# A change to a kernel

A Trainium2 kernel in raw Bass. Each change is traced through the code before it is run; then its result is given, and at the end why.

## The inputs

From the reference program:

~~~python
kernel_name = 'mk_conv_preact_d4_conv_nhwc768_17d6ec'
~~~

The reference program's inputs, by name, type and shape:

~~~text
x: float32 [2, 32, 32, 768]
L0_conv_w_qkv: float32 [1280, 768]
L0_conv_w_out: float32 [768, 768]
L1_conv_qkv_w: float32 [2304, 768]
L1_conv_qkv_b: float32 [2304]
L1_conv_proj_w: float32 [768, 768]
L1_conv_proj_b: float32 [768]
L1_conv_rel_pos_h: float32 [127, 64]
L1_conv_rel_pos_w: float32 [127, 64]
L2_conv_qkv_w: float32 [2304, 768]
L2_conv_qkv_b: float32 [2304]
L2_conv_proj_w: float32 [768, 768]
L2_conv_proj_b: float32 [768]
L3_conv_w_qkv: float32 [768, 2304]
L3_conv_b_qkv: float32 [2304]
L3_conv_w_proj: float32 [768, 768]
L3_conv_b_proj: float32 [768]
L3_conv_rel_pos_h: float32 [63, 64]
L3_conv_rel_pos_w: float32 [63, 64]
~~~

## The kernel

This version passes the check below. Parts that the changes do not touch are left out, as marked.

~~~python
from contextlib import ExitStack
import concourse.bass as bass
from concourse import mybir
F32 = mybir.dt.float32
F32R = mybir.dt.float32r
ALU = mybir.AluOpType
ACT = mybir.ActivationFunctionType
AX = mybir.AxisListType
P = 128
SIDE = 32
TOK = SIDE * SIDE
IMAGES = 2
C = 768
CH = C // P
D = 64
PAIRS = C // (2 * D)
KV_PAIRS0 = 2
GROUPS = 32
PER_GROUP = C // GROUPS
HALF = 512
QT = TOK // P
REL = 2 * SIDE - 1
RPL = 4
KSIZE = 7
GN_EPS = 1e-5
MASKED = -float(2.0 ** 60)
LAYERS = 4
def near(t):
    return max(t - 1, 0), min(t + 1, QT - 1) + 1
def steps(kind):
    if kind == 0:
        return [(kt, near(kt)[0] * P, near(kt)[1] * P) for kt in range(QT)]
    return [(kt, q, q + HALF) for kt in range(QT) for q in (0, HALF)]
def value_parts(kind, n):
    kt, lo, hi = steps(kind)[n]
    cuts = [(a, b) for a, b in ((lo, min(hi, HALF)), (max(lo, HALF), hi)) if a < b]
    before = steps(kind)[:n]
    return [(a, b, not any(s[1] < (a // HALF + 1) * HALF and s[2] > a // HALF * HALF for s in before))
            for a, b in cuts]
class Places:
    def __init__(self, maxima, round_q, shift, qf, divide, k, k_read, v, v_read, diag):
        self.maxima = maxima
        self.round_q = round_q
        self.shift = shift
        self.qf = qf
        self.divide = divide
        self.k, self.k_read = k, k_read
        self.v, self.v_read = v, v_read
        self.diag = diag
PLACES = (
    Places(maxima=(0, 1, 1, 2, 3, 3, 4, 5), round_q=6, shift=7, qf=3, divide=((2, 4, 5, 6), (2, 4, 5, 6)),
           k=(), k_read=(), v=(), v_read=(), diag=(3, 6)),
    Places(maxima=(0, 1, 3, 4, 6, 8, 10, 11), round_q=12, shift=14, qf=8, divide=((2, 5, 7, 9), (2, 5, 8, 9)),
           k=(2, 3, 5, 7, 9, 12), k_read=(6, 13), v=(2, 3, 5, 6, 7, 9, 10, 12), v_read=(7, 13), diag=(5, 12)),
)
PARTS = 8
KV = (KV_PAIRS0, PAIRS)
STEPS = (len(steps(0)), len(steps(1)))
HEADS = 2 * PAIRS
GN_STEPS = 15
RAISED = {
    "params_in": (16 * 2, 16 * 2), "mask_in": (32, 0),
    "wq_in0": (16 * 6, 16 * 10), "wq_in1": (16 * 6, 16 * 10),
    "wk_in": (16 * KV[0], 16 * KV[1]), "wv_in": (16 * KV[0], 16 * KV[1]),
    "x_in": (16 * 6, 16 * 6), "xe_in0": (16 * 3, 16 * 3), "xe_in1": (16 * 3, 16 * 3),
    "stored0": (16 * 3, 16 * 3), "stored1": (16 * 3, 16 * 3),
    "gn_dve": (GN_STEPS, GN_STEPS), "gn_pe": (4, 4), "gn_act": (1, 1), "xn_ready": (1, 1),
    "q_ps": (12, 12), "q_act0": (6, 6), "q_act1": (6, 6), "q_dve0": (6, 6), "q_dve1": (6, 6), "bk_ready": (1, 1),
    "relh_ps": (0, 16), "relw_ps": (0, 16), "relh_done": (0, 16), "relw_done": (0, 16),
    "k_ps": (2 * KV[0], 2 * KV[1]), "k_act": (2 * KV[0], 2 * KV[1]), "k_dve": (2 * KV[0], 2 * KV[1]),
    "v_ps": (2 * KV[0], 2 * KV[1]), "v_done": (2 * KV[0], 2 * KV[1]),
    "qr_ready": (HEADS, HEADS), "max_ps": (QT * HEADS, QT * HEADS), "max_done": (QT * HEADS, QT * HEADS),
    "diag_ready": (2 * HEADS, 2 * HEADS), "shift_ps": (2 * HEADS, 2 * HEADS), "shifted": (HEADS, HEADS),
    "score_ps": (HEADS * STEPS[0], HEADS * STEPS[1]), "exp_done": (HEADS * STEPS[0], HEADS * STEPS[1]),
    "value_ps": (HEADS * STEPS[0], HEADS * STEPS[1]), "o_act": (HEADS, HEADS), "o_dve": (HEADS, HEADS), "sum_act": (HEADS, HEADS),
    "qf_act": (HEADS, HEADS), "high_done": (HEADS * STEPS[0], HEADS * STEPS[1]),
    "low_done": (HEADS * STEPS[0], HEADS * STEPS[1]),
    "tallied": (HEADS * STEPS[0], HEADS * (STEPS[1] - 2)), "sum_ps": (HEADS, HEADS),
    "v_step": (4 * KV[0], 4 * KV[1]), "recip_done": (8 * PAIRS, 8 * PAIRS), "norm_done": (8 * PAIRS, 8 * PAIRS),
    "proj_ps": (12, 12), "added0": (6, 6), "added1": (6, 6),
}
LIFTED = {"pe": ("k_ps", "v_ps", "proj_ps", "shift_ps", "sum_ps"), "act": ("q_act0", "q_act1", "o_act", "sum_act", "stored0", "stored1"),
          "dve": ("q_dve0", "q_dve1", "v_done", "o_dve", "added0", "added1")}
START = {name: 1 for names in LIFTED.values() for name in names}
START["proj_ps"] = 3
NP = 4
NR = 3
GN_BESIDE = (5, 6, 7, 8)
ROOT_AT = 4
GN_AFTER = (1, 3, 5, 6, 7, 8, 9)
TALLIES = tuple(RAISED["tallied"][k] // HEADS for k in range(2))
class Unit:
    def __init__(self, kind, n, image, layer):
        self.kind, self.n, self.image, self.layer = kind, n, image, layer
    def at(self, name, local):
        first = START.get(name, 0) + (IMAGES * RAISED[name][0] if self.kind else 0)
        return self.n * RAISED[name][self.kind] + (local + first)
def build(nc, xT_in, wq_in, wk_in, wv_in, wo_in, params_in, bv_in, rel_in, onehot_in, mask_in,
          ident_in, ind_in, indT_in, out):
    with ExitStack() as ctx:
        def sb(name, shape, dt=F32):
            return ctx.enter_context(nc.sbuf_tensor(name, shape, dt))
        def ps(name):
            return ctx.enter_context(nc.psum_tensor(name, [P, 2, HALF], F32))
        xn = sb("xn", [P, CH, TOK])
        xe = sb("xe", [P, 2, TOK])
        relp = sb("relp", [P, PAIRS, TOK])
        qf = sb("qf", [P, 2, TOK])
        qo = sb("qo", [P, PAIRS, TOK])
        kop = sb("kop", [P, 2, 2, TOK])
        kr = sb("kr", [P, 2, 2, TOK], F32R)
        qr = sb("qr", [P, TOK], F32R)
# ... lines 113 to 118 left out
        diag = sb("diag", [P, 2, HALF], F32R)
# ... lines 120 to 122 left out
        par = sb("par", [P, 3, CH])
        bk8 = sb("bk8", [P, PAIRS])
# ... lines 125 to 141 left out
        maxb, scb, pvb, pjb = ps("maxb"), ps("scb"), ps("pvb"), ps("pjb")
        S = {name: ctx.enter_context(nc.semaphore(name)) for name in RAISED}
        const_in = ctx.enter_context(nc.semaphore("const_in"))
        const_done = ctx.enter_context(nc.semaphore("const_done"))
        copied = ctx.enter_context(nc.semaphore("copied"))
        passed = ctx.enter_context(nc.semaphore("passed"))
        block = ctx.enter_context(nc.Block())
        def rel_tables(slot):
            flat = wq[:, slot].rearrange("p c o -> p (c o)")[:, 0:2 * RPL * D]
            return flat.rearrange("p (a r k) -> p a r k", a=2, r=RPL)
        def raw(kind, s):
            _, lo, hi = steps(kind)[s]
            return tally[:, lo:hi] if kind and s < 2 else probs[:, s % NP, 0:hi - lo]
        def units(eng, body):
            with eng.Fori(0, IMAGES) as b:
                body(Unit(0, b, b, 0))
            with eng.Fori(0, LAYERS - 1) as layer:
                with eng.Fori(0, IMAGES) as b:
                    body(Unit(1, layer * IMAGES + b, b, layer + 1))
        def pairs_of(eng, body):
            body(0, 0, False, True)
            with eng.Fori(0, (PAIRS - 2) // 2) as i:
                body(i * 2 + 1, 1, True, True)
                body(i * 2 + 2, 0, True, True)
            body(PAIRS - 1, 1, True, False)
        def of_next(u):
            return lambda name, local: u.at(name, local + RAISED[name][u.kind])
        @block.sync
        def _(sp):
            for c in range(CH):
                sp.dma_start(xn[:, c, :], xT_in[c * P:(c + 1) * P, 0:TOK]).then_inc(S["x_in"], 16)
            for dst, src in ((ident[:], ident_in), (ind[:], ind_in), (indT[:], indT_in)):
                sp.dma_start(dst, src).then_inc(const_in, 16)
            for parity in range(2):
                for e in range(2):
                    sp.dma_start(kop[D:P, parity, e, :], onehot_in).then_inc(const_in, 16)
            def unit(u):
                for slot in range(2):
                    sp.wait_ge(S["proj_ps"], u.at("proj_ps", 2 * slot - 2))
                    sp.dma_start(wq[:, slot], wq_in[u.layer, slot]).then_inc(S[f"wq_in{slot}"], 16)
                for h in range(2):
# ... lines 183 to 193 left out
                def kv_weights(n):
                    sp.wait_ge(S["k_ps"], u.at("k_ps", n * 2))
                    sp.dma_start(wk[:], wk_in[u.layer, n]).then_inc(S["wk_in"], 16)
                    sp.wait_ge(S["v_ps"], u.at("v_ps", n * 2))
                    sp.dma_start(wv[:], wv_in[u.layer, n]).then_inc(S["wv_in"], 16)
# ... lines 199 to 206 left out
                with sp.Fori(1, KV[u.kind]) as n:
                    kv_weights(n)
                sp.wait_ge(S["k_ps"], u.at("k_ps", 2 * KV[u.kind]))
                sp.wait_ge(S["v_ps"], u.at("v_ps", 2 * KV[u.kind]))
                for h in range(2):
                    sp.wait_ge(S[f"stored{h}"], u.at(f"stored{h}", 0))
                sp.wait_ge(copied, 16 * CH)
                for c in range(CH):
                    sp.dma_start(xn[:, c, :], out[c * P:(c + 1) * P, bass.ds(u.image * -TOK + TOK, TOK)]) \
                        .then_inc(S["x_in"], 16)
                for c in range(CH):
                    slot = c % 2
                    if c < 2:
                        sp.wait_ge(*((S["relw_ps"], u.at("relw_ps", SIDE // 2)) if u.kind else
                                     (S["q_ps"], u.at("q_ps", 12))))
                    else:
                        sp.wait_ge(S["proj_ps"], u.at("proj_ps", 2 * c - 2))
                    sp.dma_start(wq[:, slot], wo_in[u.layer, c]).then_inc(S[f"wq_in{slot}"], 16)
                    sp.wait_ge(S[f"stored{slot}"], u.at(f"stored{slot}", 16 * (c // 2)))
# ... lines 226 to 228 left out
            for slot in range(2):
                sp.wait_ge(S[f"stored{slot}"], START[f"stored{slot}"] + 16 * 3 * LAYERS * IMAGES)
            sp.wait_ge(S["x_in"], 16 * 6 * (LAYERS * IMAGES + 1))
        @block.tensor
        def _(pe):
# ... lines 234 to 237 left out
            def gather(at, rhs, step):
                pe.wait_ge(S["gn_dve"], at("gn_dve", step))
                for c in range(CH):
                    mm = pe.matmul(maxb[0:GROUPS, 0, 0:1], ind[:, c, :], rhs(c), start=(c == 0), stop=(c == CH - 1))
                mm.then_inc(S["gn_pe"], 1)
            def spread(at, base, step):
                pe.wait_ge(S["gn_dve"], at("gn_dve", step))
                for c in range(CH):
                    mm = pe.matmul(maxb[:, 1, c:c + 1], indT[:, c * P:(c + 1) * P], gsum[:, base:base + 1],
                                   start=True, stop=True)
                mm.then_inc(S["gn_pe"], 1)
            def norm(at, stage):
                if stage == 0:
                    gather(at, lambda c: mv[:, c, 0:1], 2)
                elif stage == 1:
                    spread(at, 0, 3)
                elif stage == 2:
                    gather(at, lambda c: dev[:, c:c + 1], 7)
                elif stage == 3:
                    spread(at, 1, 8)
            for stage in range(4):
                norm(Unit(0, 0, 0, 0).at, stage)
            def unit(u):
                pe.wait_ge(S["xn_ready"], u.at("xn_ready", 1))
                pe.sem_inc(passed, 1)
                def q_freed(h, n):
                    pe.wait_ge(S[f"q_act{h}"], u.at(f"q_act{h}", n))
                    pe.wait_ge(S[f"q_dve{h}"], u.at(f"q_dve{h}", n))
                with pe.Fori(0, PAIRS // 2) as i:
# ... lines 267 to 277 left out
                def k_products(n, first, end):
                    if first == 0:
                        pe.wait_ge(S["wk_in"], u.at("wk_in", n * 16 + 16))
                    for i in range(first, end):
                        h, c = divmod(i, CH)
                        mm = pe.matmul(pjb[:, h, :], wk[:, c, :], xn[:, c, h * HALF:(h + 1) * HALF],
                                       start=(c == 0), stop=(c == CH - 1))
                        if c == CH - 1:
                            mm.then_inc(S["k_ps"], 1)
                def v_tile(n, t, bank):
                    if t == 0:
                        pe.wait_ge(S["wv_in"], u.at("wv_in", n * 16 + 16))
                    for c in range(CH):
                        mm = pe.matmul(bank[:, t // 4, t % 4 * P:(t % 4 + 1) * P], xn[:, c, t * P:(t + 1) * P],
                                       wv[:, c, :], start=(c == 0), stop=(c == CH - 1))
                    if t % 4 == 3:
                        mm.then_inc(S["v_ps"], 1)
                def k_is_read(n):
                    pe.wait_ge(S["k_act"], u.at("k_act", n * 2 + 2))
                    pe.wait_ge(S["k_dve"], u.at("k_dve", n * 2 + 2))
                k_products(0, 0, 2 * CH)
                if u.kind == 0:
                    for t in range(QT):
                        v_tile(0, t, scb)
                    k_is_read(0)
                    k_products(1, 0, 2 * CH)
                    pe.wait_ge(S["v_done"], u.at("v_done", 2))
                    for t in range(QT):
                        v_tile(1, t, scb)
                    pe.wait_ge(S["v_done"], u.at("v_done", 4))
                    k_is_read(1)
                if u.kind:
                    rows = qo[:].rearrange("p n (h w) -> p n h w", w=SIDE)
                    for g in range(SIDE // 2):
# ... lines 312 to 314 left out
                        if g >= 2:
                            pe.wait_ge(S["relh_done"], u.at("relh_done", g - 1))
                        for i in range(2):
                            r = 2 * g + i
# ... lines 319 to 329 left out
                        mm.then_inc(S["relw_ps"], 1)
                    pe.wait_ge(S["relh_done"], u.at("relh_done", 16))
                    pe.wait_ge(S["relw_done"], u.at("relw_done", 16))
                    pe.sem_inc(passed, 1)
                def max_tile(head, par, e, t):
                    if t == 0:
                        pe.wait_ge(S["qr_ready"], u.at("qr_ready", head + 1))
                    if u.kind == 0:
                        if t >= 2:
                            pe.wait_ge(S["max_done"], u.at("max_done", head * QT + (t - 1)))
                        lo, hi = near(t)
                        mm = pe.matmul(maxb[:, t % 2, 0:(hi - lo) * P], qr[:, t * P:(t + 1) * P],
                                       kr[:, par, e, lo * P:hi * P], start=True, stop=True)
                    else:
                        if t >= 1:
                            pe.wait_ge(S["max_done"], u.at("max_done", head * QT + t))
                        for h in range(2):
                            mm = pe.matmul(maxb[:, h, :], qr[:, t * P:(t + 1) * P],
                                           kr[:, par, e, h * HALF:(h + 1) * HALF], start=True, stop=True)
                    mm.then_inc(S["max_ps"], 1)
                def shift(head):
                    for h in range(2):
                        pe.wait_ge(S["diag_ready"], u.at("diag_ready", head * 2 + h + 1))
                        if h == 0:
                            pe.wait_ge(S["max_done"], u.at("max_done", head * QT + QT))
                        pe.matmul(maxb[:, h, :], ones_r[:], diag[:, h, :], start=True, stop=True) \
                            .then_inc(S["shift_ps"], 1)
                def values(head, par, e, n):
                    done = head * STEPS[u.kind] + n + 1
                    kt, lo, _ = steps(u.kind)[n]
                    for part, buf in (("high_done", high), ("low_done", low)):
                        pe.wait_ge(S[part], u.at(part, done))
                        if n == 0 and buf is high:
                            pe.wait_ge(S["o_act"], u.at("o_act", head))
                            pe.wait_ge(S["o_dve"], u.at("o_dve", head))
                        for a, b, first in value_parts(u.kind, n):
                            mm = pe.matmul(pvb[:, a // HALF, a % HALF:(b - 1) % HALF + 1],
                                           vop[:, par, kt, e].rearrange("p a d -> p (a d)"),
                                           buf[:, n % NR, a - lo:b - lo], start=first and buf is high, stop=True,
                                           skip_group_check=True)
                    mm.then_inc(S["value_ps"], 1)
                def row_sums(head):
                    pe.wait_ge(S["tallied"], u.at("tallied", (head + 1) * TALLIES[u.kind]))
                    pe.wait_ge(S["sum_act"], u.at("sum_act", head))
                    for h in range(2):
                        mm = pe.matmul(pjb[:, h, :], ones[:], tally[:, h * HALF:(h + 1) * HALF],
                                       start=True, stop=True)
                    mm.then_inc(S["sum_ps"], 1)
                def window(head, n, par, e, after):
                    at = PLACES[u.kind]
                    more = after or e == 0
                    pe.wait_ge(S["shifted"], u.at("shifted", head + 1))
                    pe.wait_ge(S["qf_act"], u.at("qf_act", head + 1))
                    for s, (kt, lo, hi) in enumerate(steps(u.kind)):
                        if s >= 2:
                            pe.wait_ge(S["high_done"], u.at("high_done", head * STEPS[u.kind] + (s - 1)))
                        pe.matmul(scb[:, s % 2, 0:hi - lo], kop[:, par, e, kt * P:(kt + 1) * P],
                                  qf[:, e, lo:hi], start=True, stop=True).then_inc(S["score_ps"], 1)
                        if s >= 2:
                            values(head, par, e, s - 2)
                        if more:
                            for t, place in enumerate(at.maxima):
                                if place == s:
                                    max_tile(head + 1, (1 - par) if e else par, 1 - e, t)
                            if s == at.shift:
                                shift(head + 1)
                        if after and e == 0 and s in at.k:
                            i = at.k.index(s)
                            if i == 0:
                                pe.wait_ge(S["sum_act"], u.at("sum_act", head))
                            k_products(n + 1, 2 * i, 2 * i + 2)
                        if after and e == 1 and s in at.v:
                            i = at.v.index(s)
                            if i == 0:
                                pe.wait_ge(S["sum_act"], u.at("sum_act", head))
                            v_tile(n + 1, i, pjb)
                    values(head, par, e, STEPS[u.kind] - 2)
                    values(head, par, e, STEPS[u.kind] - 1)
                    if u.kind and after:
                        if e == 0:
                            k_is_read(n + 1)
                        else:
                            pe.wait_ge(S["v_done"], u.at("v_done", (n + 1) * 2 + 2))
                    row_sums(head)
                def pair(n, par, before, after):
                    window(n * 2, n, par, 0, after)
                    window(n * 2 + 1, n, par, 1, after)
# ... lines 417 to 425 left out
                pairs_of(pe, pair)
                pe.wait_ge(S["sum_act"], u.at("sum_act", HEADS))
                of_q = RAISED["wq_in0"][u.kind] // 16 - 3
                def part(c, h, first, end):
                    bank = (pjb, scb)[c % 2]
                    for i in range(first, end):
                        mm = pe.matmul(bank[:, h, :], wq[:, c % 2, i, :], qo[:, i, h * HALF:(h + 1) * HALF],
                                       start=(i == 0), stop=(i == CH - 1))
                    if end == CH:
                        mm.then_inc(S["proj_ps"], 1)
                for c in range(CH):
                    pe.wait_ge(S[f"wq_in{c % 2}"], u.at(f"wq_in{c % 2}", 16 * (of_q + c // 2 + 1)))
                    if c == 0:
                        pe.wait_ge(S["norm_done"], u.at("norm_done", PARTS * (PAIRS - 1)))
                        for h in range(2):
                            part(c, h, 0, CH - 1)
                        pe.wait_ge(S["norm_done"], u.at("norm_done", PARTS * PAIRS))
                        for h in range(2):
                            part(c, h, CH - 1, CH)
# ... lines 445 to 449 left out
                        if 2 * c + h in GN_BESIDE:
                            norm(of_next(u), GN_BESIDE.index(2 * c + h))
                for h in range(2):
                    pe.wait_ge(S[f"added{h}"], u.at(f"added{h}", CH))
            units(pe, unit)
        @block.scalar
        def _(act):
            for name in LIFTED["act"]:
                act.sem_inc(S[name], START[name])
            for c in range(CH):
                act.dma_start(out[c * P:(c + 1) * P, :], xT_in[c * P:(c + 1) * P, :]).then_inc(copied, 16)
            def norm_root(at):
                act.wait_ge(S["gn_dve"], at("gn_dve", 9))
                act.activation(root[:], var[:], ACT.Sqrt).then_inc(S["gn_act"], 1)
            norm_root(Unit(0, 0, 0, 0).at)
            def unit(u):
                act.wait_ge(S["params_in"], u.at("params_in", RAISED["params_in"][u.kind]))
                with act.Fori(0, PAIRS) as p:
                    for h in range(2):
                        act.wait_ge(S["q_ps"], u.at("q_ps", p * 2 + h + 1))
                        act.sem_inc(passed, 1)
                        src, cols = pjb[0:D, h, :], slice(h * HALF, (h + 1) * HALF)
                        act.activation(qo[0:D, p, cols], src, ACT.Identity,
                                       bias=par[0:D, 0, bass.ds(p, 1)]).then_inc(S[f"q_act{h}"], 1)
                act.wait_ge(S["bk_ready"], u.at("bk_ready", 1))
                def k_read(n, par, h):
                    act.wait_ge(S["k_ps"], u.at("k_ps", n * 2 + h + 1))
                    act.sem_inc(passed, 1)
                    src, cols = pjb[0:D, h, :], slice(h * HALF, (h + 1) * HALF)
                    act.activation(kr[0:D, par, 0, cols], src, ACT.Identity, bias=bk8[0:D, bass.ds(n, 1)], scale=0.125)
                    act.activation(kop[0:D, par, 0, cols], src, ACT.Identity, bias=bk8[0:D, bass.ds(n, 1)],
                                   scale=0.125).then_inc(S["k_act"], 1)
                for n in range(2 if u.kind == 0 else 1):
                    for h in range(2):
                        k_read(n, n, h)
                if u.kind:
                    rows = relp[:].rearrange("r p (h w) -> r p h w", w=SIDE)
                    for g in range(SIDE // 2):
                        act.wait_ge(S["relh_ps"], u.at("relh_ps", g + 1))
                        for e in range(2):
                            src = scb[e * SIDE:(e + 1) * SIDE, g % 2, 0:2 * 192].rearrange(
                                "k (i p w) -> k i p w", i=2, w=SIDE)
                            dst = rows[e * D:e * D + SIDE, :, 2 * g:2 * g + 2, :].rearrange("k p i w -> k i p w")
                            a = act.activation(dst, src, ACT.Copy)
                        a.then_inc(S["relh_done"], 1)
                def query_operand(e, p):
                    act.sem_inc(passed, 1)
                    act.activation(qf[0:D, e, :], qo[e * D:(e + 1) * D, p, :], ACT.Copy)
                    act.activation(qf[D + SIDE:P, e, :], relp[e * D + SIDE:(e + 1) * D, p, :],
                                   ACT.Copy).then_inc(S["qf_act"], 1)
                for h in range(2):
                    act.wait_ge(S[f"q_dve{h}"], u.at(f"q_dve{h}", PAIRS))
                if u.kind:
                    act.wait_ge(S["relw_done"], u.at("relw_done", 16))
                else:
                    act.wait_ge(S["mask_in"], u.at("mask_in", 32))
                query_operand(0, 0)
                def window(head, n, par, e, after):
                    at = PLACES[u.kind]
                    for s, (kt, lo, hi) in enumerate(steps(u.kind)):
                        done = head * STEPS[u.kind] + s
                        act.wait_ge(S["score_ps"], u.at("score_ps", done + 1))
                        if s == 0:
                            act.wait_ge(S["sum_ps"], u.at("sum_ps", head))
                        if s >= NP + 2 * u.kind:
                            act.wait_ge(S["low_done"], u.at("low_done", done - (NP - 1)))
                            act.wait_ge(S["tallied"], u.at("tallied", head * TALLIES[u.kind]
                                                           + (s - (NP - 1) - 2 * u.kind)))
                        act.activation(raw(u.kind, s), scb[:, s % 2, 0:hi - lo], ACT.Exp) \
                            .then_inc(S["exp_done"], 1)
                        if s >= NR:
                            act.wait_ge(S["value_ps"], u.at("value_ps", done - (NR - 1)))
                        act.activation(high[:, s % NR, 0:hi - lo], scb[:, s % 2, 0:hi - lo],
                                       ACT.Exp).then_inc(S["high_done"], 1)
                        if s == at.qf and (after or e == 0):
                            query_operand(1 - e, n + e)
                        if after and e == 0 and s in at.k_read:
                            k_read(n + 1, 1 - par, at.k_read.index(s))
                    act.wait_ge(S["value_ps"], u.at("value_ps", (head + 1) * STEPS[u.kind]))
                    act.sem_inc(passed, 1)
                    act.activation(qo[e * D:(e + 1) * D, n, :].rearrange("p (a b) -> p a b", a=2),
                                   pvb[0:D, :, :], ACT.Copy).then_inc(S["o_act"], 1)
                    act.wait_ge(S["sum_ps"], u.at("sum_ps", head + 1))
                    act.sem_inc(passed, 1)
                    act.activation(relp[e * D:(e + 1) * D, n, :].rearrange("p (a b) -> p a b", a=2),
                                   pjb[e * D:(e + 1) * D, :, :], ACT.Copy).then_inc(S["sum_act"], 1)
                def pair(n, par, before, after):
                    window(n * 2, n, par, 0, after)
                    window(n * 2 + 1, n, par, 1, after)
# ... lines 539 to 548 left out
        def _(dve):
# ... lines 550 to 552 left out
            dve.wait_ge(const_in, 16 * 7)
            dve.tensor_copy(kr[D:P, :, :, :], kop[D:P, :, :, :]).then_inc(const_done, 1)
            dve.wait_ge(const_done, 2)
            dve.tensor_copy(ones_r[:], ones[:]).then_inc(const_done, 1)
            dve.wait_ge(const_done, 3)
            def norm(at, stage):
                def did(ins, step):
                    ins.then_inc(S["gn_dve"], 1)
                    dve.wait_ge(S["gn_dve"], at("gn_dve", step))
                    dve.sem_inc(passed, 1)
                if stage in (0, 1):
                    if stage == 0:
                        dve.wait_ge(S["x_in"], at("x_in", 16 * CH))
                    for c in range(stage * CH // 2, (stage + 1) * CH // 2):
                        for h in range(2):
# ... lines 568 to 604 left out
            def unit(u):
                dve.wait_ge(S["params_in"], u.at("params_in", RAISED["params_in"][u.kind]))
                dve.tensor_scalar(bk8[:], par[:, 1, :], 0.125, None, ALU.mult).then_inc(S["bk_ready"], 1)
                with dve.Fori(0, PAIRS) as p:
                    for h in range(2):
                        dve.wait_ge(S["q_ps"], u.at("q_ps", p * 2 + h + 1))
                        src, cols = pjb[D:P, h, :], slice(h * HALF, (h + 1) * HALF)
                        dve.tensor_scalar(qo[D:P, p, cols], src, par[D:P, 0, bass.ds(p, 1)], None,
                                          ALU.add).then_inc(S[f"q_dve{h}"], 1)
                def k_read(n, par, h):
                    dve.wait_ge(S["k_ps"], u.at("k_ps", n * 2 + h + 1))
                    src, cols = pjb[D:P, h, :], slice(h * HALF, (h + 1) * HALF)
                    dve.tensor_scalar(kr[0:D, par, 1, cols], src, 0.125, bk8[D:P, bass.ds(n, 1)], ALU.mult, ALU.add)
                    dve.tensor_scalar(kop[0:D, par, 1, cols], src, 0.125, bk8[D:P, bass.ds(n, 1)], ALU.mult,
                                      ALU.add).then_inc(S["k_dve"], 1)
                def v_read(n, par, g, bank):
                    dve.wait_ge(S["v_done"], u.at("v_done", n * 2 + g))
                    dve.wait_ge(S["v_ps"], u.at("v_ps", n * 2 + g + 1))
                    bias = bv[:, bass.ds(n * P, P)].rearrange("p (e d) -> p e d", e=2).unsqueeze(1)
                    dve.tensor_tensor(vraw[:], bank[:, g, :].rearrange("p (t e d) -> p t e d", t=4, e=2),
                                      bias.to_broadcast([P, 4, 2, D]), ALU.add).then_inc(S["v_step"], 1)
                    dve.wait_ge(S["v_step"], u.at("v_step", n * 4 + 2 * g + 1))
                    dve.sem_inc(passed, 1)
                    rounded, rest = (vop[:, par, 4 * g:4 * g + 4, :, part, :] for part in range(2))
                    dve.tensor_copy(rounded, vraw[:]).then_inc(S["v_step"], 1)
                    dve.wait_ge(S["v_step"], u.at("v_step", n * 4 + 2 * g + 2))
                    dve.tensor_tensor(rest, vraw[:], rounded.bitcast(F32), ALU.subtract).then_inc(S["v_done"], 1)
                dve.wait_ge(S["bk_ready"], u.at("bk_ready", 1))
                for n in range(2 if u.kind == 0 else 1):
                    for h in range(2):
                        k_read(n, n, h)
                    if u.kind == 0:
                        v_read(n, n, 0, scb)
                        v_read(n, n, 1, scb)
                if u.kind:
                    rows = relp[:].rearrange("r p (h w) -> r p h w", w=SIDE)
                    for g in range(SIDE // 2):
                        dve.wait_ge(S["relw_ps"], u.at("relw_ps", g + 1))
                        for e in range(2):
                            src = maxb[D + e * SIDE:D + (e + 1) * SIDE, g % 2, 0:2 * 192].rearrange(
                                "k (i p h) -> k i p h", i=2, h=SIDE)
                            dst = rows[e * D + SIDE:(e + 1) * D, :, :, 2 * g:2 * g + 2].rearrange("k p h i -> k i p h")
                            a = dve.tensor_copy(dst, src)
                        a.then_inc(S["relw_done"], 1)
                def round_q(head, e, p):
                    dve.tensor_copy(qr[0:D, :], qo[e * D:(e + 1) * D, p, :])
                    dve.tensor_copy(qr[D:P, :], relp[e * D:(e + 1) * D, p, :]).then_inc(S["qr_ready"], 1)
                def reduce(head, e, t):
                    dve.wait_ge(S["max_ps"], u.at("max_ps", head * QT + t + 1))
                    if u.kind == 0:
                        src = maxb[:, t % 2, 0:(near(t)[1] - near(t)[0]) * P]
                    else:
                        src = maxb[:].rearrange("p a b -> p (a b)")
                    dve.tensor_reduce(negmax[:, e, t:t + 1], src, AX.X, ALU.max, negate=True) \
                        .then_inc(S["max_done"], 1)
                def shift(head, e, p):
                    dve.wait_ge(S["shift_ps"], u.at("shift_ps", head * 2 + 2))
                    rows, terms = (x.rearrange("p (a b) -> p a b", a=2)
                                   for x in (qf[D:D + SIDE, e, :], relp[e * D:e * D + SIDE, p, :]))
                    dve.tensor_tensor(rows, maxb[D:D + SIDE, :, :], terms, ALU.add).then_inc(S["shifted"], 1)
                def split(head, s):
                    done = head * STEPS[u.kind] + s
                    _, lo, hi = steps(u.kind)[s]
                    dve.wait_ge(S["high_done"], u.at("high_done", done + 1))
                    if s >= NR:
                        dve.wait_ge(S["value_ps"], u.at("value_ps", done - (NR - 1)))
                    dve.tensor_tensor(low[:, s % NR, 0:hi - lo], raw(u.kind, s),
                                      high[:, s % NR, 0:hi - lo].bitcast(F32), ALU.subtract) \
                        .then_inc(S["low_done"], 1)
                def add_low(head, e, p):
                    dve.wait_ge(S["o_act"], u.at("o_act", head + 1))
                    o = qo[e * D:(e + 1) * D, p, :].rearrange("p (a b) -> p a b", a=2)
                    dve.tensor_tensor(o, pvb[D:P, :, :], o, ALU.add).then_inc(S["o_dve"], 1)
                def divide(n, part):
                    if part == 0:
                        dve.wait_ge(S["o_dve"], u.at("o_dve", n * 2 + 2))
                        dve.wait_ge(S["sum_act"], u.at("sum_act", n * 2 + 2))
                        dve.sem_inc(passed, 1)
                    cols = slice(part * (TOK // PARTS), (part + 1) * (TOK // PARTS))
                    dve.reciprocal(relp[:, n, cols], relp[:, n, cols]).then_inc(S["recip_done"], 1)
                    dve.wait_ge(S["recip_done"], u.at("recip_done", n * PARTS + part + 1))
                    dve.tensor_tensor(qo[:, n, cols], qo[:, n, cols], relp[:, n, cols], ALU.mult) \
                        .then_inc(S["norm_done"], 1)
                def window(head, n, par, e, before, after):
                    at = PLACES[u.kind]
                    more = after or e == 0
                    for s in range(STEPS[u.kind]):
                        split(head, s)
                        if more:
                            for t, place in enumerate(at.maxima):
                                if place == s:
                                    reduce(head + 1, 1 - e, t)
                            if s == at.shift:
                                shift(head + 1, 1 - e, n + e)
                        if after and s == at.round_q:
                            round_q(head + 2, e, n + 1)
                        if before and s in at.divide[e]:
                            divide(n - 1, at.divide[e].index(s) + e * PARTS // 2)
                        if after and e == 0 and s in at.k_read:
                            k_read(n + 1, 1 - par, at.k_read.index(s))
                        if after and e == 1 and s in at.v_read:
                            v_read(n + 1, 1 - par, at.v_read.index(s), pjb)
                    add_low(head, e, n)
                def pair(n, par, before, after):
                    window(n * 2, n, par, 0, before, after)
                    window(n * 2 + 1, n, par, 1, before, after)
                for h in range(2):
                    dve.wait_ge(S[f"q_act{h}"], u.at(f"q_act{h}", PAIRS))
                    dve.wait_ge(S[f"q_dve{h}"], u.at(f"q_dve{h}", PAIRS))
                if u.kind:
                    dve.wait_ge(S["relh_done"], u.at("relh_done", 16))
                    dve.wait_ge(S["relw_done"], u.at("relw_done", 16))
                else:
                    dve.wait_ge(S["mask_in"], u.at("mask_in", 32))
                dve.sem_inc(passed, 1)
                round_q(0, 0, 0)
                for t in range(QT):
                    reduce(0, 0, t)
                    if u.kind and t == 4:
                        v_read(0, 0, 0, scb)
                round_q(1, 1, 0)
                shift(0, 0, 0)
                if u.kind:
                    v_read(0, 0, 1, scb)
                pairs_of(dve, pair)
                for part in range(PARTS):
                    divide(PAIRS - 1, part)
                for c in range(CH):
                    dve.wait_ge(S[f"xe_in{c % 2}"], u.at(f"xe_in{c % 2}", 16 * (c // 2 + 1)))
                    for h in range(2):
                        dve.wait_ge(S["proj_ps"], u.at("proj_ps", c * 2 + h + 1))
                        cols = slice(h * HALF, (h + 1) * HALF)
                        dve.scalar_tensor_tensor(xe[:, c % 2, cols], (pjb, scb)[c % 2][:, h, :], par[:, 2, c:c + 1],
                                                 xe[:, c % 2, cols], ALU.add, ALU.add).then_inc(S[f"added{h}"], 1)
                        j = 2 * c + h
                        if j in GN_AFTER:
# ... lines 741 to 743 left out
        def _(pool):
            pool.wait_ge(const_in, 16 * 7)
            def unit(u):
                def diagonals(head, e, h):
                    pool.wait_ge(S["max_done"], u.at("max_done", head * QT + 4 * h + 4))
                    pool.wait_ge(S["shift_ps"], u.at("shift_ps", head * 2))
                    pool.tensor_tensor(
                        diag[:, h, :].rearrange("p (t q) -> p t q", t=4),
                        ident[:].unsqueeze(1).to_broadcast([P, 4, P]),
                        negmax[:, e, 4 * h:4 * h + 4].unsqueeze(2).to_broadcast([P, 4, P]),
                        ALU.mult).then_inc(S["diag_ready"], 1)
                def add_up(head, s):
                    done = head * STEPS[u.kind] + s
                    kt, lo, hi = steps(u.kind)[s]
                    if u.kind and s < 2:
                        return
                    pool.wait_ge(S["exp_done"], u.at("exp_done", done + 1))
                    if u.kind and s < 4:
                        pool.wait_ge(S["low_done"], u.at("low_done", done - 1))
                    if s > 2 * u.kind:
                        pool.wait_ge(S["tallied"], u.at("tallied", head * TALLIES[u.kind] + (s - 2 * u.kind)))
                    known = hi if u.kind else max(near(kt - 1)[1] * P if kt else 0, lo)
                    src = probs[:, s % NP, :]
                    if known < hi:
                        pool.sem_inc(passed, 1)
                        a = pool.tensor_copy(tally[:, known:hi], src[:, known - lo:hi - lo])
                    if known > lo:
                        a = pool.tensor_tensor(tally[:, lo:known], tally[:, lo:known], src[:, 0:known - lo], ALU.add)
                    a.then_inc(S["tallied"], 1)
                def window(head, e, more):
                    for s in range(STEPS[u.kind]):
                        add_up(head, s)
                        if more and s in PLACES[u.kind].diag:
                            diagonals(head + 1, 1 - e, PLACES[u.kind].diag.index(s))
                def pair(n, par, before, after):
                    window(n * 2, 0, True)
                    window(n * 2 + 1, 1, after)
                for h in range(2):
                    diagonals(0, 0, h)
                pairs_of(pool, pair)
            units(pool, unit)
_SHAPES = [("xT_in", (C, IMAGES * TOK)), ("wq_in", (LAYERS, PAIRS, P, CH, P)), ("wk_in", (LAYERS, PAIRS, P, CH, P)),
# ... lines 786 to 789 left out
def lay_out(inputs):
    import numpy as np
    def blocks(w):
        n = w.shape[1] // P
        full = np.zeros((PAIRS, P, CH, P), np.float32)
        full[:n] = w.reshape(CH, P, n, P).transpose(2, 1, 0, 3)
        return full
# ... lines 797 to 803 left out
    wo = [g["L0_conv_w_out"].T, g["L1_conv_proj_w"].T, g["L2_conv_proj_w"].T, g["L3_conv_w_proj"]]
    def bias(i, part):
        return zero if qkvb[i] is None else qkvb[i][part * C:(part + 1) * C]
    params = np.stack([np.stack([b.reshape(CH, P).T for b in (bias(i, 0), bias(i, 1), ob[i])], axis=1)
                       for i in range(LAYERS)])
    rel = np.zeros((LAYERS - 1, P, 2, SIDE, 2, SIDE), np.float32)
    which = np.arange(SIDE)[:, None] - np.arange(SIDE)[None] + SIDE - 1
# ... lines 811 to 818 left out
    def window(at):
        first = np.clip(at - KSIZE // 2, 0, SIDE - KSIZE)[None]
        return np.where((k >= first) & (k < first + KSIZE), 0.0, MASKED)
# ... lines 822 to 838 left out
def kernel(**inputs):
# ... lines 840 to 845 left out
    for name, shape in _SHAPES:
        arrays[name] = np.ascontiguousarray(laid[name])
        assert arrays[name].shape == shape and arrays[name].dtype == np.float32, name
        args[name] = nc.dram_tensor(name, shape, F32, kind="ExternalInput").ap()
    out = nc.dram_tensor("out", (C, IMAGES * TOK), F32, kind="ExternalOutput").ap()
# ... lines 851 to 854 left out
~~~

## The check

Each version is built for the chip and then run in the instruction-level simulator with its race detector on. The run must end, and the outputs must be finite and agree with the reference within bounds. A version can fail by a data race, a semaphore race, a deadlock, NaN or inf, wrong values, a read of memory that it has not written, or a refusal by the build. The simulator fills memory that was never written with NaN and refuses most reads of bytes that still belong to an earlier tile.

## Change 1, to the kernel above

~~~diff
--- before.py
+++ after.py
@@ -48,10 +48,10 @@
         self.v, self.v_read = v, v_read
         self.diag = diag
 PLACES = (
-    Places(maxima=(0, 1, 1, 2, 3, 3, 4, 5), round_q=6, shift=7, qf=3, divide=((2, 4, 5, 6), (2, 4, 5, 6)),
+    Places(maxima=(0, 1, 1, 2, 3, 3, 4, 5), round_q=(6, 7), shift=7, qf=(2, 3), divide=((2, 4, 5, 6), (2, 4, 5, 6)),
            k=(), k_read=(), v=(), v_read=(), diag=(3, 6)),
-    Places(maxima=(0, 1, 3, 4, 6, 8, 10, 11), round_q=12, shift=14, qf=8, divide=((2, 5, 7, 9), (2, 5, 8, 9)),
-           k=(2, 3, 5, 7, 9, 12), k_read=(6, 13), v=(2, 3, 5, 6, 7, 9, 10, 12), v_read=(7, 13), diag=(5, 12)),
+    Places(maxima=(0, 2, 3, 5, 6, 8, 9, 11), round_q=(12, 13), shift=14, qf=(3, 4), divide=((4, 7, 10, 12), (1, 4, 10, 12)),
+           k=(1, 3, 4, 7, 9, 12), k_read=(6, 14), v=(1, 3, 4, 6, 7, 9, 10, 12), v_read=(7, 13), diag=(5, 12)),
 )
 PARTS = 8
 KV = (KV_PAIRS0, PAIRS)
@@ -67,7 +67,7 @@
     "gn_dve": (GN_STEPS, GN_STEPS), "gn_pe": (4, 4), "gn_act": (1, 1), "xn_ready": (1, 1),
     "q_ps": (12, 12), "q_act0": (6, 6), "q_act1": (6, 6), "q_dve0": (6, 6), "q_dve1": (6, 6), "bk_ready": (1, 1),
     "relh_ps": (0, 16), "relw_ps": (0, 16), "relh_done": (0, 16), "relw_done": (0, 16),
-    "k_ps": (2 * KV[0], 2 * KV[1]), "k_act": (2 * KV[0], 2 * KV[1]), "k_dve": (2 * KV[0], 2 * KV[1]),
+    "k_ps": (2 * KV[0], 2 * KV[1]), "k_act": (2 * KV[0], 2 * KV[1]),
     "v_ps": (2 * KV[0], 2 * KV[1]), "v_done": (2 * KV[0], 2 * KV[1]),
     "qr_ready": (HEADS, HEADS), "max_ps": (QT * HEADS, QT * HEADS), "max_done": (QT * HEADS, QT * HEADS),
     "diag_ready": (2 * HEADS, 2 * HEADS), "shift_ps": (2 * HEADS, 2 * HEADS), "shifted": (HEADS, HEADS),
@@ -79,7 +79,7 @@
     "v_step": (4 * KV[0], 4 * KV[1]), "recip_done": (8 * PAIRS, 8 * PAIRS), "norm_done": (8 * PAIRS, 8 * PAIRS),
     "proj_ps": (12, 12), "added0": (6, 6), "added1": (6, 6),
 }
-LIFTED = {"pe": ("k_ps", "v_ps", "proj_ps", "shift_ps", "sum_ps"), "act": ("q_act0", "q_act1", "o_act", "sum_act", "stored0", "stored1"),
+LIFTED = {"pe": ("k_ps", "v_ps", "proj_ps", "shift_ps", "sum_ps", "max_ps"), "act": ("q_act0", "q_act1", "o_act", "sum_act", "stored0", "stored1"),
           "dve": ("q_dve0", "q_dve1", "v_done", "o_dve", "added0", "added1")}
 START = {name: 1 for names in LIFTED.values() for name in names}
 START["proj_ps"] = 3
@@ -294,7 +294,6 @@
                         mm.then_inc(S["v_ps"], 1)
                 def k_is_read(n):
                     pe.wait_ge(S["k_act"], u.at("k_act", n * 2 + 2))
-                    pe.wait_ge(S["k_dve"], u.at("k_dve", n * 2 + 2))
                 k_products(0, 0, 2 * CH)
                 if u.kind == 0:
                     for t in range(QT):
@@ -456,6 +455,7 @@
         def _(act):
             for name in LIFTED["act"]:
                 act.sem_inc(S[name], START[name])
+            act.wait_ge(S["x_in"], 16 * CH)
             for c in range(CH):
                 act.dma_start(out[c * P:(c + 1) * P, :], xT_in[c * P:(c + 1) * P, :]).then_inc(copied, 16)
             def norm_root(at):
@@ -475,10 +475,12 @@
                 def k_read(n, par, h):
                     act.wait_ge(S["k_ps"], u.at("k_ps", n * 2 + h + 1))
                     act.sem_inc(passed, 1)
-                    src, cols = pjb[0:D, h, :], slice(h * HALF, (h + 1) * HALF)
-                    act.activation(kr[0:D, par, 0, cols], src, ACT.Identity, bias=bk8[0:D, bass.ds(n, 1)], scale=0.125)
-                    act.activation(kop[0:D, par, 0, cols], src, ACT.Identity, bias=bk8[0:D, bass.ds(n, 1)],
-                                   scale=0.125).then_inc(S["k_act"], 1)
+                    cols = slice(h * HALF, (h + 1) * HALF)
+                    for e in range(2):
+                        for dst in (kr, kop):
+                            a = act.activation(dst[0:D, par, e, cols], pjb[e * D:(e + 1) * D, h, :], ACT.Identity,
+                                               bias=bk8[e * D:(e + 1) * D, bass.ds(n, 1)], scale=0.125)
+                    a.then_inc(S["k_act"], 1)
                 for n in range(2 if u.kind == 0 else 1):
                     for h in range(2):
                         k_read(n, n, h)
@@ -492,18 +494,33 @@
                             dst = rows[e * D:e * D + SIDE, :, 2 * g:2 * g + 2, :].rearrange("k p i w -> k i p w")
                             a = act.activation(dst, src, ACT.Copy)
                         a.then_inc(S["relh_done"], 1)
-                def query_operand(e, p):
+                def query_operand(e, p, half):
                     act.sem_inc(passed, 1)
-                    act.activation(qf[0:D, e, :], qo[e * D:(e + 1) * D, p, :], ACT.Copy)
-                    act.activation(qf[D + SIDE:P, e, :], relp[e * D + SIDE:(e + 1) * D, p, :],
-                                   ACT.Copy).then_inc(S["qf_act"], 1)
+                    if half == 0:
+                        act.activation(qf[0:D, e, :], qo[e * D:(e + 1) * D, p, :], ACT.Copy)
+                    else:
+                        act.activation(qf[D + SIDE:P, e, :], relp[e * D + SIDE:(e + 1) * D, p, :],
+                                       ACT.Copy).then_inc(S["qf_act"], 1)
+                def round_q(head, e, p, half):
+                    if half == 0:
+                        act.wait_ge(S["max_ps"], u.at("max_ps", head * QT))
+                        act.sem_inc(passed, 1)
+                        act.activation(qr[0:D, :], qo[e * D:(e + 1) * D, p, :], ACT.Copy)
+                    else:
+                        act.activation(qr[D:P, :], relp[e * D:(e + 1) * D, p, :],
+                                       ACT.Copy).then_inc(S["qr_ready"], 1)
                 for h in range(2):
                     act.wait_ge(S[f"q_dve{h}"], u.at(f"q_dve{h}", PAIRS))
                 if u.kind:
                     act.wait_ge(S["relw_done"], u.at("relw_done", 16))
                 else:
                     act.wait_ge(S["mask_in"], u.at("mask_in", 32))
-                query_operand(0, 0)
+                for half in range(2):
+                    round_q(0, 0, 0, half)
+                for half in range(2):
+                    query_operand(0, 0, half)
+                for half in range(2):
+                    round_q(1, 1, 0, half)
                 def window(head, n, par, e, after):
                     at = PLACES[u.kind]
                     for s, (kt, lo, hi) in enumerate(steps(u.kind)):
@@ -521,8 +538,10 @@
                             act.wait_ge(S["value_ps"], u.at("value_ps", done - (NR - 1)))
                         act.activation(high[:, s % NR, 0:hi - lo], scb[:, s % 2, 0:hi - lo],
                                        ACT.Exp).then_inc(S["high_done"], 1)
-                        if s == at.qf and (after or e == 0):
-                            query_operand(1 - e, n + e)
+                        if s in at.qf and (after or e == 0):
+                            query_operand(1 - e, n + e, at.qf.index(s))
+                        if after and s in at.round_q:
+                            round_q(head + 2, e, n + 1, at.round_q.index(s))
                         if after and e == 0 and s in at.k_read:
                             k_read(n + 1, 1 - par, at.k_read.index(s))
                     act.wait_ge(S["value_ps"], u.at("value_ps", (head + 1) * STEPS[u.kind]))
@@ -611,12 +630,6 @@
                         src, cols = pjb[D:P, h, :], slice(h * HALF, (h + 1) * HALF)
                         dve.tensor_scalar(qo[D:P, p, cols], src, par[D:P, 0, bass.ds(p, 1)], None,
                                           ALU.add).then_inc(S[f"q_dve{h}"], 1)
-                def k_read(n, par, h):
-                    dve.wait_ge(S["k_ps"], u.at("k_ps", n * 2 + h + 1))
-                    src, cols = pjb[D:P, h, :], slice(h * HALF, (h + 1) * HALF)
-                    dve.tensor_scalar(kr[0:D, par, 1, cols], src, 0.125, bk8[D:P, bass.ds(n, 1)], ALU.mult, ALU.add)
-                    dve.tensor_scalar(kop[0:D, par, 1, cols], src, 0.125, bk8[D:P, bass.ds(n, 1)], ALU.mult,
-                                      ALU.add).then_inc(S["k_dve"], 1)
                 def v_read(n, par, g, bank):
                     dve.wait_ge(S["v_done"], u.at("v_done", n * 2 + g))
                     dve.wait_ge(S["v_ps"], u.at("v_ps", n * 2 + g + 1))
@@ -629,13 +642,10 @@
                     dve.tensor_copy(rounded, vraw[:]).then_inc(S["v_step"], 1)
                     dve.wait_ge(S["v_step"], u.at("v_step", n * 4 + 2 * g + 2))
                     dve.tensor_tensor(rest, vraw[:], rounded.bitcast(F32), ALU.subtract).then_inc(S["v_done"], 1)
-                dve.wait_ge(S["bk_ready"], u.at("bk_ready", 1))
-                for n in range(2 if u.kind == 0 else 1):
-                    for h in range(2):
-                        k_read(n, n, h)
-                    if u.kind == 0:
-                        v_read(n, n, 0, scb)
-                        v_read(n, n, 1, scb)
+                if u.kind == 0:
+                    for n in range(2):
+                        for g in range(2):
+                            v_read(n, n, g, scb)
                 if u.kind:
                     rows = relp[:].rearrange("r p (h w) -> r p h w", w=SIDE)
                     for g in range(SIDE // 2):
@@ -646,9 +656,6 @@
                             dst = rows[e * D + SIDE:(e + 1) * D, :, :, 2 * g:2 * g + 2].rearrange("k p h i -> k i p h")
                             a = dve.tensor_copy(dst, src)
                         a.then_inc(S["relw_done"], 1)
-                def round_q(head, e, p):
-                    dve.tensor_copy(qr[0:D, :], qo[e * D:(e + 1) * D, p, :])
-                    dve.tensor_copy(qr[D:P, :], relp[e * D:(e + 1) * D, p, :]).then_inc(S["qr_ready"], 1)
                 def reduce(head, e, t):
                     dve.wait_ge(S["max_ps"], u.at("max_ps", head * QT + t + 1))
                     if u.kind == 0:
@@ -689,21 +696,20 @@
                     at = PLACES[u.kind]
                     more = after or e == 0
                     for s in range(STEPS[u.kind]):
-                        split(head, s)
+                        if s:
+                            split(head, s)
                         if more:
                             for t, place in enumerate(at.maxima):
                                 if place == s:
                                     reduce(head + 1, 1 - e, t)
-                            if s == at.shift:
-                                shift(head + 1, 1 - e, n + e)
-                        if after and s == at.round_q:
-                            round_q(head + 2, e, n + 1)
+                        if s == 0:
+                            split(head, s)
                         if before and s in at.divide[e]:
                             divide(n - 1, at.divide[e].index(s) + e * PARTS // 2)
-                        if after and e == 0 and s in at.k_read:
-                            k_read(n + 1, 1 - par, at.k_read.index(s))
                         if after and e == 1 and s in at.v_read:
                             v_read(n + 1, 1 - par, at.v_read.index(s), pjb)
+                    if more:
+                        shift(head + 1, 1 - e, n + e)
                     add_low(head, e, n)
                 def pair(n, par, before, after):
                     window(n * 2, n, par, 0, before, after)
@@ -717,12 +723,10 @@
                 else:
                     dve.wait_ge(S["mask_in"], u.at("mask_in", 32))
                 dve.sem_inc(passed, 1)
-                round_q(0, 0, 0)
                 for t in range(QT):
                     reduce(0, 0, t)
                     if u.kind and t == 4:
                         v_read(0, 0, 0, scb)
-                round_q(1, 1, 0)
                 shift(0, 0, 0)
                 if u.kind:
                     v_read(0, 0, 1, scb)
~~~

### Trace

1. Hunks in order.
- `PLACES`: `round_q` and `qf` become pairs; `maxima`, `divide`, `k`, `k_read`, `v` move for kind 1, while shift, diag and v_read keep their steps.
- `RAISED`: `k_dve` goes.
- `LIFTED["pe"]`: `max_ps` is added, so its START is 1.
- `k_is_read`: only `k_act` is awaited.
- Scalar start: a wait on `x_in` is added before the copies into `out`.
- Scalar `k_read`: writes `kr` and `kop` for both e, from `pjb[e*D:(e+1)*D]`.
- `query_operand`: split in two halves. `round_q` (writes `qr`, reads `qo`, `relp`) moves from vector to scalar with a `max_ps` wait.
- Vector: loses `k_read`, `round_q` and the `bk_ready` wait; `split(0)` follows the reduces of step 0; `shift` moves to the window's end.

2. `max_ps` count. `u.at` adds START to every wait, so `reduce` waiting for `head * QT + t + 1` still means t+1 tiles of that head. The lift itself belongs in tensor lines partly left out (234 to 237), the place where the other lifted names must also be raised. In `round_q`, `u.at("max_ps", head * QT)` for head 2 means 16 tiles, hence heads 0 and 1. The matmuls reading the old `qr` are finished before the overwrite. For head 0 the count covers the preceding unit. No fault.

3. Can the moved `round_q` deadlock? In kind 1 window 0, the tensor queue issues tile 7 of head 1 at s=11, needing `max_done` 7, which is tile 6, reduced by vector at s=9. Scalar asks for the 16 tiles at s=12, after `high` 12, whose score follows step 11 on the tensor queue. Tensor then needs `qr_ready` for head 2 in window 1, step 0; scalar supplies it at s=13 of window 0. In kind 0, tile 7 goes at s=5 and the halves run at 6 and 7. The last window pair has `after` false, and heads 0 and 1 are rounded up front, giving 12 increments against HEADS = 12. No cycle.

4. Vector at s=0: `reduce(head + 1, 1 - e, 0)` now precedes `split(head, 0)`. Tensor issues score 0, then max tile 0, without needing `low_done` 0. `values(..., 0)` comes at s=2. It proceeds. In kind 0 at s=1, tile 2 waits on tile 0, reduced at s=0; at s=3, tile 5 waits on tile 3, reduced at s=2. These also proceed.

5. `shift` at the end: it waits on `shift_ps` `head*2 + 2`, and tensor issues it at s=14 or s=7 after `diag_ready`. The next window waits for `shifted`, and tensor needs nothing from it earlier. `maxb` is not overwritten before that wait, because max tiles for head+2 start within the next window. Closed by `pe.wait_ge(S["shifted"], u.at("shifted", head + 1))`.

6. `k_read` on scalar: the partition starts are 0 or 64 for both source and bias, legal for the engine. Scalar waits for `bk_ready` before its first one. Products 0 to 5 end at s=4, read at 6; 6 to 11 end at 12, read at 14. `kr[:, 1 - par]` was last read in the preceding windows, and `k_ps` follows those matmuls in tensor order; the Trainium skill (TensorE page) says matmuls complete in program order. `k_is_read` on `k_act` alone covers all four reads, since the increment sits on the last. Closed. `x_in` reaches 96 from the six first loads, and further raises wait on `copied`; that wait is clean too.

7. `query_operand` halves at 3, 4: the `qf[:, 1-e]` slot was last read by the preceding head's scores, all awaited. The increment is on the second half. Fine.

8. Sources of the moved `round_q`. It reads `relp[e * D:(e + 1) * D, p, :]`, all 64 rows, while `query_operand` reads only `relp[e * D + SIDE:(e + 1) * D]`. Who writes rows e*D to e*D+SIDE in kind 1? Scalar itself, in the loop `dst = rows[e * D:e * D + SIDE, :, 2 * g:2 * g + 2, :]`, raising `relh_done`. Vector writes the other 32 rows, raising `relw_done`. The old `round_q` ran on vector after both `dve.wait_ge(S["relh_done"], ... 16)` and the `relw_done` wait. Those waits stay on vector; scalar has only `act.wait_ge(S["relw_done"], u.at("relw_done", 16))`.

9. Does something else imply `relh_done` 16 on scalar? `relw_done` 16 needs tensor group g=15, which printed code holds behind `relh_done` `g - 1` = 14. So groups 0 to 13 are confirmed; groups 14 and 15, image rows 28 to 31, are not. Tensor's wait for `relh_done` 16 precedes max tiles, but scalar's `round_q(0, 0, 0, ...)` waits only on `max_ps` at 0, met by the preceding unit. The `q_dve` waits are older. Lines 312 to 314 and 319 to 329 are left out and cannot be relied on for group 15, whose copy comes after its own products.

10. Is scalar queue order enough? The queue is FIFO, but FIFO issue is not completion. The Trainium skill's VectorE page warns that same-engine read-after-write without a semaphore reads stale data, and names a scalar-engine accumulator output used as the next op's scale as a case. One activation, `qr[0:D, :]`, lies between, as does `sem_inc(passed)`, a sequencer instruction that is no completion signal. On vector this code waits on its own increments (`v_step`, `recip_done`, `relw_done`), consistent with a detector that demands them. So the copy of groups 14, 15 into `relp[0:32, 0]` and the read by `round_q(0, 0, 0, 1)` have nothing ordering them.

11. For `qo[0:D, 0]`, also written by scalar: `k_ps` is awaited, and tensor's first products reuse `pjb` after `q_freed`; the call lines are left out (267 to 277), so this stays unjudged. In kind 0, `relp` comes from `mask_in`, awaited. Hence unit kind 1 is where the gap opens. `round_q(1, 1, 0, ...)` is behind `max_ps` of head 0, which tensor issues after `relh_done` 16, so that one is ordered.

12. Weighing: the schedule, counts and operands hold. The one unguarded access is scalar's read of its own `relh` rows of `relp` for head 0 in kind 1 units, its wait left on vector. In actual values the copy probably lands in time, so a race report would come before wrong numbers. The forecast is a data race, with doubt about whether the detector accepts in-order accesses on the scalar engine.

Verdict before the run: it fails with a data race (chance of passing: 36 in 100).

### Result

The version failed with a data race.

~~~text
RaceCondition: Single-core race (core 0)
READ(relp) without proper synchronization with prior op WRITE(relp) which is Activation instruction #654, but this READ is only synchronized with Activation instructions through #653.
Prior Instruction I-5590 : ACT Activation wait:S[relh_ps]>=R[Activation_tmp_5587] out=[dt.float32@relp_set+896:[[6144, 32], [32, 2], [1024, 6], [1, 32]]] in=[dt.float32@scb_set:[[1024, 32], [1, 384]], 0, 1, 0] func=ActivationFunctionType.Copy 
Current Instruction I-5611 : ACT Activation out=[dt.float32r@qr_set+65536:[[1024, 64], [1, 1024]]] in=[dt.float32@relp_set:[[6144, 64], [1, 1024]], 0, 1, 0] func=ActivationFunctionType.Copy  update:S[qr_ready]++1
~~~

## Trying a fix

Steps 8 to 10 found it. Activation #654 writes `relp` at offset 896, column 28*32: group 14, e=0. The READ, I-5611, is `round_q(0, 0, 0, 1)`, ordered only through #653, group 13. Scalar must wait for its own `relh_done` 16 before rounding.

~~~diff
--- before.py
+++ after.py
@@ -513,4 +513,5 @@
                     act.wait_ge(S[f"q_dve{h}"], u.at(f"q_dve{h}", PAIRS))
                 if u.kind:
+                    act.wait_ge(S["relh_done"], u.at("relh_done", 16))
                     act.wait_ge(S["relw_done"], u.at("relw_done", 16))
                 else:
~~~

The sixteenth `relh_done` rises when the e=1 copy of group 15 completes, after every earlier copy on the same queue, so all of scalar's `relp` rows are ordered before `round_q`. The increments stand ahead of the wait on the scalar queue, so the wait adds no cycle, and later increments come after it. What remains is a second fault in the kind 1 windows, which the stopped run may not have reached; the printed counts there show none. Chance of passing: 84 in 100.

The patched version passed the check.

The pass confirms that waiting for `relh_done` 16 on scalar cures the fault, and that no second one was hidden behind it for this check; the patched version was not run on a chip. The wait orders the reads that need it and keeps every hunk of the change. It also holds back half 0 of `round_q`, which reads only `qo`; in kind 1 units, the same wait just before half 1 of `round_q(0, 0, 0, half)` would also serve.

## Why change 1 failed

The check's rule decides it: program order on the scalar engine does not order a read after a write; the VectorE page of the Trainium skill supports it. Before the change, `round_q` ran on vector behind both waits, and scalar's `query_operand` skipped the `relh` rows. Harm on a chip is unclear: that page saw one intervening vector op remove stale reads; here at least two activations intervene, on scalar.

The trace in hindsight. Steps 8 and 9 decided it: the `relh` rows, and the count that proves groups 0 to 13 and leaves 14 and 15.

Step 10 is false in "One activation, `qr[0:D, :]`, lies between": the last copy into `relp[0:32]` is group 15, e = 0, so the e = 1 copy and `qr[0:D, :]` make two; from the reported copy there are four.

Step 12's doubt about in-order accesses on scalar is settled for this checker: it objects. Step 11 left `qo[0:D, 0]` open on omitted lines; the check finds that read ordered. In kind 1 the message counts scalar's activations through #653, past those `qo` writes, as ordered, and no wait stands between the two halves of `round_q`. In kind 0 the patch adds no wait, and the version passed. Step 2's raising of `max_ps` rested on omitted lines too, and the pass bears it out.

To carry over. When a read moves to another engine, even to the one that wrote part of those bytes, the waits it stood behind must move too, unless the waits already there, or for that engine's own writes an explicit drain, prove every one of the writes; count how many they prove.
